# A change to a kernel

A Trainium2 kernel in Tile for eight cores. Each change is traced through the code before it is run; then its result is given, and at the end why.

## The inputs

From the reference program:

~~~python
kernel_name = 'mk_macaron_d1_jaxref_r4_95fe4b'
~~~

The reference program's inputs, by name, type and shape, before any split over the cores:

~~~text
L0_attn_x: bfloat16 [8, 1024, 256]
L0_attn_ln_g: bfloat16 [256]
L0_attn_ln_b: bfloat16 [256]
L0_attn_Wq: bfloat16 [256, 256]
L0_attn_bq: bfloat16 [256]
L0_attn_Wk: bfloat16 [256, 256]
L0_attn_bk: bfloat16 [256]
L0_attn_Wv: bfloat16 [256, 256]
L0_attn_bv: bfloat16 [256]
L0_attn_Wp: bfloat16 [256, 256]
L0_attn_Wo: bfloat16 [256, 256]
L0_attn_bo: bfloat16 [256]
L0_attn_u_bias: bfloat16 [16, 16]
L0_attn_v_bias: bfloat16 [16, 16]
L0_ffn_weight: bfloat16 [256, 256]
L0_ffn_aux_weight1: bfloat16 [256, 256]
L0_ffn_aux_weight2: bfloat16 [256, 256]
L0_ffn_bias: bfloat16 [256]
~~~

## The kernel

This version passes the check below.

~~~python
import math
import numpy as np
import concourse.bass as bass
from concourse import mybir
F32 = mybir.dt.float32
BF16 = mybir.dt.bfloat16
F16 = mybir.dt.float16
I32 = mybir.dt.int32
ALU = mybir.AluOpType
ACTF = mybir.ActivationFunctionType
AX = mybir.AxisListType
S = 1024
D = 256
H = 16
DH = 16
NF = 55
ROW_C = 2 * NF
ROW_SH = ROW_C + DH
NR = ROW_SH + 1
STAND_GAIN = 0.85
STAND_OFF = 31.0
EPS = 1e-5
def input_shard_spec():
    return {"L0_attn_x": (("core_a", "core_b", "hbm"), None, None)}
def _tables():
    w = np.exp(np.arange(0, D, 2) * (-math.log(10000.0) / D))
    m = np.arange(S)[:, None]
    pe = np.stack([np.sin(m * w), np.cos(m * w)], -1).reshape(S, D)
    nhi = 35
    nlo = NF - nhi
    lo = np.arange(nlo) / (nlo - 1) * w[nhi] * 1.05
    f = np.concatenate([w[:nhi], lo])
    def basis(t):
        t = np.asarray(t, np.float64)[:, None]
        return np.concatenate([np.cos(t * f), np.sin(t * f)], 1)
    B = basis(np.arange(S))
    u, s, vt = np.linalg.svd(B, full_matrices=False)
    X = vt.T @ ((s / (s**2 + 1e-6))[:, None] * (u.T @ pe))
    xt = np.zeros((D, 129))
    xt[:, : 2 * NF] = X.T
    xt[:, 128] = -(X.T @ basis([-1])[0])
    phi_l = np.zeros((128, S))
    phi_u = np.zeros((128, S))
    phi_l[: 2 * NF] = basis(np.arange(S) + S).T
    phi_u[: 2 * NF] = basis(np.arange(S)).T
    phi_l[ROW_SH] = phi_u[ROW_SH] = 1.0
    ctab = np.zeros((128, S))
    stab = np.zeros((128, S))
    r = (np.arange(S) + 1)[None, :] * f[:, None]
    ctab[: 2 * NF] = np.concatenate([np.cos(r), np.cos(r)])
    ctab[ROW_C:ROW_SH] = 1.0
    stab[: 2 * NF] = np.concatenate([-np.sin(r), np.sin(r)])
    sela = np.zeros((128, 128))
    for hl in range(8):
        for d in range(DH):
            sela[hl * DH + d, ROW_C + d] = 1.0
    bmask = np.kron(np.eye(8), np.ones((DH, 1)))
    jj, ii = np.arange(128)[:, None], np.arange(128)[None, :]
    m1 = (ii == jj - 1).astype(np.float64)
    return dict(
        xt=xt.astype(np.float16), phi_l=phi_l.astype(np.float16), phi_u=phi_u.astype(np.float16),
        ctab=ctab.astype(np.float16), stab=stab.astype(np.float16), sela=sela.astype(np.float32),
        bmask=bmask.astype(np.float32), m1=m1.astype(np.float16),
        mu=(ii < jj).astype(np.uint16), ident=np.eye(128).astype(np.float16),
        row0=(jj == 0).astype(np.float32),
    )
def kernel(tc, ins, outs):
    nc = tc.nc
    out = outs[0]
    ins = {k: v[(slice(None),) * len(v.shape)] for k, v in ins.items()}
    T = _tables()
    dram = {k: nc.inline_tensor(v, name="cst_" + k)[:, :] for k, v in T.items()}
    with tc.sbuf_pool(name="const", bufs=1) as cp, \
         tc.sbuf_pool(name="work", bufs=2) as wp, \
         tc.sbuf_pool(name="ev", bufs=1) as ep, \
         tc.sbuf_pool(name="lp", bufs=3) as lp, \
         tc.sbuf_pool(name="tp", bufs=3) as tp, \
         tc.sbuf_pool(name="pp", bufs=3) as pp, \
         tc.psum_pool(name="psc", bufs=2) as psc, \
         tc.psum_pool(name="psm", bufs=3) as psm, \
         tc.psum_pool(name="pacc", bufs=1) as pacc:
        def mtile(shape, dt=F32):
            return psm.tile(shape, dt, name="m", tag="m")
        x_sb = cp.tile([128, 8, D], BF16, name="x_sb")
        xv = ins["L0_attn_x"][0].rearrange("(t p) d -> p t d", p=128)
        for t in (4, 5, 6, 7, 0, 1, 2, 3):
            (nc.sync if t % 2 == 0 else nc.scalar).dma_start(out=x_sb[:, t, :], in_=xv[:, t, :])
        def wload(name, eng):
            w = cp.tile([128, 2, D], BF16, name="w_" + name)
            eng.dma_start(out=w[:], in_=ins[name].rearrange("(k p) n -> p k n", p=128))
            return w
        w0 = wload("L0_ffn_weight", nc.sync)
        w1 = wload("L0_ffn_aux_weight1", nc.scalar)
        w2 = wload("L0_ffn_aux_weight2", nc.sync)
        def cload(k, dt):
            a = T[k]
            tl = cp.tile(list(a.shape), dt, name="c_" + k)
            nc.gpsimd.dma_start(out=tl[:], in_=dram[k][:, :])
            return tl
        ident = cload("ident", F16)
        rows = cp.tile([1, 3, D], BF16, name="rows")
        for i, k in enumerate(("L0_ffn_bias", "L0_attn_bv", "L0_attn_bo")):
            nc.gpsimd.dma_start(out=rows[:, i, :], in_=ins[k].unsqueeze(0))
        vrow = cp.tile([12, 128], BF16, name="vrow")
        for i, k in enumerate(("L0_attn_ln_g", "L0_attn_ln_b", "L0_attn_bq", "L0_attn_bk")):
            nc.gpsimd.dma_start(out=vrow[2 * i : 2 * i + 2, :], in_=ins[k].rearrange("(k p) -> k p", p=128))
        nc.gpsimd.dma_start(out=vrow[8:10, :], in_=ins["L0_attn_v_bias"].rearrange("(k h) d -> k (h d)", k=2))
        nc.gpsimd.dma_start(out=vrow[10:12, :], in_=ins["L0_attn_u_bias"].rearrange("(k h) d -> k (h d)", k=2))
        uvr = cp.tile([16, 2, DH], BF16, name="uvr")
        nc.gpsimd.dma_start(out=uvr[:, 0, :], in_=ins["L0_attn_u_bias"][:, :])
        nc.gpsimd.dma_start(out=uvr[:, 1, :], in_=ins["L0_attn_v_bias"][:, :])
        wq = wload("L0_attn_Wq", nc.sync)
        wk = wload("L0_attn_Wk", nc.sync)
        wv = wload("L0_attn_Wv", nc.sync)
        wpp = wload("L0_attn_Wp", nc.sync)
        wo = wload("L0_attn_Wo", nc.sync)
        xt_sb = cp.tile([128, 2, 129], F16, name="xt_sb")
        nc.gpsimd.dma_start(out=xt_sb[:], in_=dram["xt"].rearrange("(k p) n -> p k n", p=128))
        bmask = cload("bmask", F32)
        sela = cload("sela", F32)
        ctab = cload("ctab", F16)
        stab = cload("stab", F16)
        m1 = cload("m1", F16)
        mu = cp.tile([128, 4, 128], mybir.dt.uint16, name="mu")
        for a in range(4):
            nc.gpsimd.dma_start(out=mu[:, a, :], in_=dram["mu"][:, :])
        row0 = cload("row0", F32)
        NK = 4
        KLU = [cp.tile([128, 2, S], F16, name=f"KLU{i}") for i in range(NK)]
        for i in range(NK):
            nc.sync.dma_start(out=KLU[i][:, 0, :], in_=dram["phi_l"][:, :])
            nc.sync.dma_start(out=KLU[i][:, 1, :], in_=dram["phi_u"][:, :])
        onesr = cp.tile([1, 128], BF16, name="onesr")
        nc.vector.memset(onesr[:], 1.0)
        identb = cp.tile([128, 128], BF16, name="identb")
        nc.vector.tensor_copy(out=identb[:], in_=ident[:])
        pt = mtile([128, 12], BF16)
        nc.tensor.transpose(pt[:], vrow[:], identb[0:12, 0:12])
        vcol = cp.tile([128, 12], F32, name="vcol")
        nc.vector.tensor_copy(out=vcol[:], in_=pt[:])
        G_, B_, BQ, BK, VB = (vcol[:, 2 * i : 2 * i + 2] for i in range(5))
        UB = vcol[:, 10:12]
        uvc = cp.tile([128, 2], F32, name="uvc")
        nc.vector.tensor_sub(out=uvc[:], in0=UB, in1=VB)
        bqv = cp.tile([128, 2], F32, name="bqv")
        nc.vector.tensor_add(out=bqv[:], in0=BQ, in1=VB)
        crf = cp.tile([16, DH], F32, name="crf")
        nc.vector.tensor_sub(out=crf[:], in0=uvr[:, 0, :], in1=uvr[:, 1, :])
        crr32 = cp.tile([16, 128], F32, name="crr32")
        nc.vector.memset(crr32[:], 0.0)
        nc.vector.tensor_copy(out=crr32[:, ROW_C : ROW_C + DH], in_=crf[:])
        ident32 = cp.tile([128, 128], F32, name="ident32")
        nc.vector.tensor_copy(out=ident32[:], in_=ident[:])
        pc = mtile([128, 16], F32)
        nc.tensor.transpose(pc[:], crr32[:], ident32[0:16, 0:16])
        crow = cp.tile([128, 16], F32, name="crow")
        nc.vector.tensor_copy(out=crow[:], in_=pc[:])
        w0T = cp.tile([128, 2, D], BF16, name="w0T")
        for a in range(2):
            pw = mtile([128, 2, 128], BF16)
            for k in range(2):
                nc.tensor.transpose(pw[:, k, :], w0[:, k, a * 128 : (a + 1) * 128], identb[:])
            nc.vector.tensor_copy(out=w0T[:, a, :], in_=pw[:].rearrange("p k n -> p (k n)"))
        def mm256(lhs, rhs, name):
            o = cp.tile([128, 2, D], BF16, name=name)
            for a in range(2):
                p = mtile([128, D])
                for k in range(2):
                    nc.tensor.matmul(p[:], lhsT=lhs[:, k, a * 128 : (a + 1) * 128], rhs=rhs[:, k, :], start=(k == 0), stop=(k == 1))
                nc.vector.tensor_copy(out=o[:, a, :], in_=p[:])
            return o
        w01T = mm256(w1, w0T, "w01T")
        wf = mm256(w01T, w2, "wf")
        GA = cp.tile([128, 2, 8, 128], F16, name="GA")
        wblk = cp.tile([128, 2, 8], F16, name="wblk")
        for kk in range(2):
            pg = mtile([128, 129])
            for k in range(2):
                nc.tensor.matmul(pg[:], lhsT=wpp[:, k, kk * 128 : (kk + 1) * 128], rhs=xt_sb[:, k, :], start=(k == 0), stop=(k == 1))
            ga = wp.tile([128, 128], F32, name="ga")
            gb = wp.tile([128, 1], F32, name="gb")
            nc.vector.tensor_add(out=ga[:], in0=pg[:, 0:128], in1=sela[:])
            nc.vector.tensor_copy(out=gb[:], in_=pg[:, 128:129])
            for hl in range(8):
                nc.gpsimd.tensor_scalar(out=GA[:, kk, hl, :], in0=ga[:], scalar1=bmask[:, hl : hl + 1], scalar2=None, op0=ALU.mult)
            nc.vector.tensor_scalar(out=wblk[:, kk, :], in0=bmask[:], scalar1=gb[:, 0:1], scalar2=None, op0=ALU.mult)
        def rsqrt(dst, var, n, a, b):
            v = wp.tile([128, n], F32, name=f"rv{n}")
            nc.vector.tensor_scalar(out=v[:], in0=var, scalar1=a, scalar2=b, op0=ALU.mult, op1=ALU.add)
            sh = wp.tile([128, n], I32, name=f"rs{n}")
            nc.vector.tensor_scalar(out=sh[:], in0=v[:].bitcast(I32), scalar1=1, scalar2=None, op0=ALU.logical_shift_right)
            y = wp.tile([128, n], F32, name=f"ry{n}")
            nc.vector.tensor_scalar(out=y[:].bitcast(I32), in0=sh[:], scalar1=-1.0, scalar2=float(0x5F3759DF), op0=ALU.mult, op1=ALU.add)
            tmp = wp.tile([128, n], F32, name=f"rt{n}")
            for it in range(3):
                nc.vector.tensor_mul(out=tmp[:], in0=y[:], in1=y[:])
                nc.vector.tensor_mul(out=tmp[:], in0=tmp[:], in1=v[:])
                nc.vector.tensor_scalar(out=tmp[:], in0=tmp[:], scalar1=-0.5, scalar2=1.5, op0=ALU.mult, op1=ALU.add)
                nc.vector.tensor_mul(out=(dst if it == 2 else y[:]), in0=y[:], in1=tmp[:])
        def stats(src, mv):
            st = wp.tile([128, 6], F32, name="bnst")
            nc.vector.bn_stats(out=st[:], in_=src)
            nc.vector.bn_aggr(out=mv, in_=st[:])
        def ffn(xhatT_src, p):
            for k in range(2):
                nc.tensor.matmul(p, lhsT=xhatT_src[:, k, :], rhs=wf[:, k, :], start=(k == 0), stop=False)
            nc.tensor.matmul(p, lhsT=onesr[:], rhs=rows[:, 0, :], start=False, stop=True)
        def transposed(src, idt, dt, name):
            p = mtile([128, 2, 128], dt)
            for k in range(2):
                nc.tensor.transpose(p[:, k, :], src[:, k * 128 : (k + 1) * 128], idt[:])
            o = wp.tile([128, 2, 128], dt, name=name)
            return p, o
        x1 = cp.tile([128, 8, D], F32, name="x1")
        xnT = cp.tile([128, 2, S + 1], F16, name="xnT")
        for half in (1, 0):
            ts = range(4 * half, 4 * half + 4)
            mv = wp.tile([128, 4, 2], F32, name="mv")
            rs = wp.tile([128, 4], F32, name="rs")
            for t in ts:
                stats(x_sb[:, t, :], mv[:, t % 4, :])
            rsqrt(rs[:], mv[:, :, 1], 4, 1.0, EPS)
            for t in ts:
                xh = wp.tile([128, D], BF16, name="xh")
                nc.vector.tensor_scalar(out=xh[:], in0=x_sb[:, t, :], scalar1=mv[:, t % 4, 0:1], scalar2=rs[:, t % 4 : t % 4 + 1], op0=ALU.subtract, op1=ALU.mult)
                p, xhT = transposed(xh, identb, BF16, "xhT")
                nc.scalar.copy(out=xhT[:], in_=p[:])
                ph = mtile([128, D])
                ffn(xhT, ph[:])
                th = wp.tile([128, D], F32, name="th")
                nc.scalar.activation(out=th[:], in_=ph[:], func=ACTF.Tanh)
                nc.vector.scalar_tensor_tensor(out=x1[:, t, :], in0=th[:], scalar=0.5, in1=x_sb[:, t, :], op0=ALU.mult, op1=ALU.add)
            mv2 = wp.tile([128, 4, 2], F32, name="mv2")
            rs2 = wp.tile([128, 4], F32, name="rs2")
            for t in ts:
                stats(x1[:, t, :], mv2[:, t % 4, :])
            rsqrt(rs2[:], mv2[:, :, 1], 4, 1.0 + EPS, EPS * EPS)
            for t in ts:
                xh = wp.tile([128, D], F16, name="xh2")
                nc.vector.tensor_scalar(out=xh[:], in0=x1[:, t, :], scalar1=mv2[:, t % 4, 0:1], scalar2=rs2[:, t % 4 : t % 4 + 1], op0=ALU.subtract, op1=ALU.mult)
                p = mtile([128, 2, 128], F16)
                for k in range(2):
                    nc.tensor.transpose(p[:, k, :], xh[:, k * 128 : (k + 1) * 128], ident[:])
                for k in range(2):
                    nc.scalar.activation(out=xnT[:, k, t * 128 : (t + 1) * 128], in_=p[:, k, :], func=ACTF.Identity, scale=G_[:, k : k + 1], bias=B_[:, k : k + 1])
        qvT = cp.tile([128, 2, S], F16, name="qvT")
        kT = cp.tile([128, 2, S], F16, name="kT")
        V = cp.tile([128, 8, H, DH + 1], BF16, name="V")
        nc.vector.memset(V[:].rearrange("p t h d -> p (t h d)"), 1.0)
        kmv = cp.tile([128, 2, 2], F32, name="kmv")
        krs = cp.tile([128, 2], F32, name="krs")
        kap = cp.tile([128, 2, H], F16, name="kap")
        nc.vector.memset(kap[:].rearrange("p a b -> p (a b)"), 0.0)
        mrow = cp.tile([H, S], F16, name="mrow")
        for half in (1, 0):
            sl = slice(half * 512, half * 512 + 512)
            pk = []
            for kk in range(2):
                p = mtile([128, 512])
                for k in range(2):
                    nc.tensor.matmul(p[:], lhsT=wk[:, k, kk * 128 : (kk + 1) * 128], rhs=xnT[:, k, sl], start=(k == 0), stop=(k == 1))
                if half == 1:
                    stats(p[:], kmv[:, kk, :])
                nc.vector.tensor_scalar(out=kT[:, kk, sl], in0=p[:], scalar1=kmv[:, kk, 0:1], scalar2=None, op0=ALU.subtract)
            if half == 1:
                rsqrt(krs[:], kmv[:, :, 1], 2, 1.0, 1e-12)
                nc.vector.tensor_mul(out=krs[:], in0=krs[:], in1=kmv[:, :, 1])
                for kk in range(2):
                    nc.vector.tensor_scalar(out=kap[:, kk, 8 * kk : 8 * kk + 8], in0=bmask[:], scalar1=krs[:, kk : kk + 1], scalar2=STAND_GAIN, op0=ALU.mult, op1=ALU.mult)
            pm = mtile([H, 512])
            for kk in range(2):
                p = mtile([128, 512])
                for k in range(2):
                    nc.tensor.matmul(p[:], lhsT=wq[:, k, kk * 128 : (kk + 1) * 128], rhs=xnT[:, k, sl], start=(k == 0), stop=(k == 1))
                nc.vector.tensor_scalar(out=qvT[:, kk, sl], in0=p[:], scalar1=bqv[:, kk : kk + 1], scalar2=None, op0=ALU.add)
                qa = wp.tile([128, 512], F16, name="qa")
                nc.scalar.activation(out=qa[:], in_=qvT[:, kk, sl], func=ACTF.Abs, bias=uvc[:, kk : kk + 1])
                nc.tensor.matmul(pm[:], lhsT=kap[:, kk, :], rhs=qa[:], start=(kk == 0), stop=(kk == 1))
            nc.vector.tensor_scalar(out=mrow[:, sl], in0=pm[:], scalar1=-1.0, scalar2=-4.0 * STAND_OFF, op0=ALU.mult, op1=ALU.add)
            for t in range(4 * half, 4 * half + 4):
                p = mtile([128, D])
                for k in range(2):
                    nc.tensor.matmul(p[:], lhsT=xnT[:, k, t * 128 : (t + 1) * 128], rhs=wv[:, k, :], start=(k == 0), stop=False)
                nc.tensor.matmul(p[:], lhsT=onesr[:], rhs=rows[:, 1, :], start=False, stop=True)
                nc.vector.tensor_copy(out=V[:, t, :, 0:DH], in_=p[:].rearrange("p (h d) -> p h d", h=H))
        pe_ = mtile([128, 8, H])
        for J in range(8):
            for kk in range(2):
                nc.tensor.matmul(pe_[:, J, kk * 8 : kk * 8 + 8], lhsT=qvT[:, kk, J * 128 : (J + 1) * 128], rhs=wblk[:, kk, :], start=(J == 0 and kk == 0), stop=True, skip_group_check=True)
        ne = cp.tile([128, 8, H], F16, name="ne")
        nc.vector.tensor_copy(out=ne[:], in_=pe_[:])
        ec = cp.tile([128, 8, H], F16, name="ec")
        nc.vector.tensor_scalar(out=ec[:], in0=pe_[:], scalar1=row0[:, 0:1], scalar2=None, op0=ALU.mult)
        zs = cp.tile([128, H], F16, name="zs")
        nc.vector.memset(zs[:], 0.0)
        CH = ((4, 4), (0, 4))
        cstate = {}
        class Unit:
            pass
        units = []
        for ci, (I0, n) in enumerate(CH):
            for h in range(H):
                u = Unit()
                u.ci, u.I0, u.n, u.h, u.kk, u.hl = ci, I0, n, h, h // 8, h % 8
                u.idx = len(units)
                u.sl = slice(I0 * 128, (I0 + n) * 128)
                runs = []
                for J in range(8):
                    jd = min(max(J - I0, 0), n)
                    if jd > 0:
                        runs.append((J, 1, 0, jd))
                    lo = jd + 1 if 0 <= J - I0 < n else jd
                    if lo < n:
                        runs.append((J, 0, lo, n))
                u.tiles, pos = [], 0
                for J, up, x0, x1_ in runs:
                    while x0 < x1_:
                        b = pos % 4
                        w = min(x1_ - x0, 4 - b)
                        if pos % 8 == 0:
                            u.tiles.append([])
                        u.tiles[-1].append((J, up, x0, w, pos % 8, n + pos))
                        pos += w
                        x0 += w
                units.append(u)
        def chunk(ci):
            if ci not in cstate:
                c = Unit()
                I0, n = CH[ci]
                c.HO = wp.tile([128, 4, D], F16, name="HO")
                c.groups = {}
                cstate[ci] = c
            return cstate[ci]
        def prep(u):
            c = chunk(u.ci)
            W = u.n * 128
            g = u.h // 4
            if g not in c.groups:
                LA = lp.tile([128, 4, 514], F16, name="LA")
                UA = lp.tile([128, 4, 512], F16, name="UA")
                nc.gpsimd.dma_start(out=LA[ROW_SH : ROW_SH + 1, :, 0:W], in_=mrow[4 * g : 4 * g + 4, u.sl])
                nc.gpsimd.dma_start(out=UA[ROW_SH : ROW_SH + 1, :, 0:W], in_=mrow[4 * g : 4 * g + 4, u.sl])
                c.groups[g] = (LA, UA)
            LA, UA = c.groups[g]
            u.L, u.U = LA[:, u.h % 4, :], UA[:, u.h % 4, :]
            L, U, h = u.L, u.U, u.h
            pa = mtile([128, 512])
            nc.tensor.matmul(pa[:, 0:W], lhsT=GA[:, u.kk, u.hl, :], rhs=qvT[:, u.kk, u.sl], start=True, stop=True)
            u.ta = tp.tile([128, 512], F16, name="ta")
            u.tb = tp.tile([128, 512], F16, name="tb")
            nc.vector.tensor_scalar(out=u.ta[:, 0:W], in0=pa[:, 0:W], scalar1=crow[:, h : h + 1], scalar2=None, op0=ALU.add)
            nc.sync.dma_start(out=u.tb[0:NF, 0:W], in_=u.ta[NF:ROW_C, 0:W])
            nc.sync.dma_start(out=u.tb[NF:ROW_C, 0:W], in_=u.ta[0:NF, 0:W])
            nc.vector.tensor_mul(out=L[0:ROW_SH, 0:W], in0=u.ta[0:ROW_SH, 0:W], in1=ctab[0:ROW_SH, u.sl])
            nc.gpsimd.tensor_copy(out=L[0:ROW_SH, W : W + 1], in_=zs[0:ROW_SH, h : h + 1])
            u.dg = tp.tile([128, 4, 128], F16, name="dg")
            nc.gpsimd.tensor_tensor(out=u.dg[:, 0 : u.n, :], in0=m1[:].unsqueeze(1).to_broadcast([128, u.n, 128]), in1=ne[:, u.I0 : u.I0 + u.n, h : h + 1].to_broadcast([128, u.n, 128]), op=ALU.mult)
        def prep2(u):
            L, U, W, h = u.L, u.U, u.n * 128, u.h
            u.K = KLU[u.idx % NK]
            par = slice(u.hl * DH, u.hl * DH + DH)
            nc.sync.dma_start(out=u.K[ROW_C : ROW_C + DH, :, :], in_=kT[par, u.kk, :].unsqueeze(1).to_broadcast([DH, 2, S]))
            nc.vector.tensor_mul(out=u.tb[0:ROW_C, 0:W], in0=u.tb[0:ROW_C, 0:W], in1=stab[0:ROW_C, u.sl])
            nc.vector.tensor_add(out=L[0:ROW_C, 0:W], in0=L[0:ROW_C, 0:W], in1=u.tb[0:ROW_C, 0:W])
            nc.sync.dma_start(out=U[0:ROW_C, 0:W], in_=L[0:ROW_C, 1 : W + 1])
            nc.sync.dma_start(out=U[ROW_C:ROW_SH, 0:W], in_=L[ROW_C:ROW_SH, 0:W])
            if u.ci + 1 < len(CH):
                nc.gpsimd.tensor_copy(out=zs[0:ROW_SH, h : h + 1], in_=L[0:ROW_SH, 0:1])
        def diag_up(u):
            n = u.n
            u.uw = mtile([128, 4, 128])
            for jd in range(n):
                J = u.I0 + jd
                nc.tensor.matmul(u.uw[:, jd, :], lhsT=u.K[0:NR, 1, J * 128 : (J + 1) * 128], rhs=u.U[0:NR, jd * 128 : (jd + 1) * 128], start=(jd == 0), stop=True, skip_group_check=True)
            nc.vector.tensor_add(out=u.uw[:, 0:n, :], in0=u.uw[:, 0:n, :], in1=u.dg[:, 0:n, :])
        def diag_lo(u):
            n = u.n
            u.dw = mtile([128, 4, 128])
            for jd in range(n):
                J = u.I0 + jd
                nc.tensor.matmul(u.dw[:, jd, :], lhsT=u.K[0:NR, 0, J * 128 : (J + 1) * 128], rhs=u.L[0:NR, jd * 128 : (jd + 1) * 128], start=(jd == 0), stop=True, skip_group_check=True)
            nc.vector.copy_predicated(u.dw[:, 0:n, :], mu[:, 0:n, :], u.uw[:, 0:n, :])
            u.P = pp.tile([128, 32, 128], BF16, name="P")
        def diag_exp(u):
            nc.scalar.activation(out=u.P[:, 0 : u.n, :], in_=u.dw[:, 0 : u.n, :], func=ACTF.Exp, scale=0.25)
            return (u, [(u.I0 + jd, jd, jd) for jd in range(u.n)], True, False)
        def score(u, k):
            sc = psc.tile([128, 8, 128], F32, name="sc")
            seen = set()
            pv = []
            for J, up, x0, w, pos, slot in u.tiles[k]:
                b = pos // 4
                o = sc[:, pos : pos + w, :].rearrange("p a b -> p (a b)")
                rhs = (u.U if up else u.L)[0:NR, x0 * 128 : (x0 + w) * 128]
                corr = up and x0 <= J - 1 - u.I0 < x0 + w
                nc.tensor.matmul(o, lhsT=u.K[0:NR, up, J * 128 : (J + 1) * 128], rhs=rhs, start=b not in seen, stop=not corr, skip_group_check=True)
                seen.add(b)
                if corr:
                    nc.tensor.matmul(o[:, w * 128 - 1 : w * 128], lhsT=ident[:], rhs=ec[:, J, u.h : u.h + 1], start=False, stop=True, skip_group_check=True)
                pv += [(J, x0 + i, slot + i) for i in range(w)]
            nb = sum(t[3] for t in u.tiles[k])
            s0 = u.tiles[k][0][5]
            nc.scalar.activation(out=u.P[:, s0 : s0 + nb, :], in_=sc[:, 0:nb, :], func=ACTF.Exp, scale=0.25)
            return (u, pv, False, k == len(u.tiles) - 1)
        def pv_mm(item):
            u, blocks, first, last = item
            if first:
                u.acc = pacc.tile([128, 4, DH + 1], F32, name="acc")
            for q, (J, it, slot) in enumerate(blocks):
                nc.tensor.matmul(u.acc[:, it, :], lhsT=u.P[:, slot, :], rhs=V[:, J, u.h, :], start=(first and q == 0), stop=last, skip_group_check=True)
            if last:
                n, h = u.n, u.h
                rec = wp.tile([128, 4, 1], F32, name="rec")
                nc.vector.reciprocal(out=rec[:, 0:n, :], in_=u.acc[:, 0:n, DH : DH + 1])
                nc.vector.tensor_mul(out=cstate[u.ci].HO[:, 0:n, h * DH : (h + 1) * DH], in0=u.acc[:, 0:n, 0:DH], in1=rec[:, 0:n, :].to_broadcast([128, n, DH]))
                if h == H - 1:
                    work.extend(tail(u.ci))
        def tail(ci):
            I0, n = CH[ci]
            HO = cstate[ci].HO
            x2 = wp.tile([128, 4, D], F32, name="x2")
            mv = wp.tile([128, 4, 2], F32, name="mv")
            rs = wp.tile([128, 4], F32, name="rs")
            yt = wp.tile([128, 4, D], BF16, name="yt")
            st = {}
            def t1(it):
                p = mtile([128, 2, 128], F16)
                for k in range(2):
                    nc.tensor.transpose(p[:, k, :], HO[:, it, k * 128 : (k + 1) * 128], ident[:])
                st[it] = wp.tile([128, 2, 128], F16, name="hT")
                nc.vector.tensor_copy(out=st[it][:], in_=p[:])
            def t2(it):
                hT = st[it]
                po = mtile([128, D])
                for k in range(2):
                    nc.tensor.matmul(po[:], lhsT=hT[:, k, :], rhs=wo[:, k, :], start=(k == 0), stop=False)
                nc.tensor.matmul(po[:], lhsT=onesr[:], rhs=rows[:, 2, :], start=False, stop=True)
                nc.vector.tensor_add(out=x2[:, it, :], in0=po[:], in1=x1[:, I0 + it, :])
                stats(x2[:, it, :], mv[:, it, :])
            def t3():
                rsqrt(rs[:, 0:n], mv[:, 0:n, 1], n, 1.0, EPS)
            def t4(it):
                xh = wp.tile([128, D], BF16, name="xh")
                nc.vector.tensor_scalar(out=xh[:], in0=x2[:, it, :], scalar1=mv[:, it, 0:1], scalar2=rs[:, it : it + 1], op0=ALU.subtract, op1=ALU.mult)
                p, xhT = transposed(xh, identb, BF16, "xhT")
                nc.vector.tensor_copy(out=xhT[:], in_=p[:])
                st[it] = xhT
            def t5(it):
                ph = mtile([128, D])
                ffn(st[it], ph[:])
                th = wp.tile([128, D], F32, name="th")
                nc.scalar.activation(out=th[:], in_=ph[:], func=ACTF.Tanh)
                nc.vector.scalar_tensor_tensor(out=yt[:, it, :], in0=th[:], scalar=0.5, in1=x2[:, it, :], op0=ALU.mult, op1=ALU.add)
            def t6():
                every = ep.tile([128, 8, 4 * D], BF16, name="every")
                ev = every[:, :, 0 : n * D]
                with tc.collective(replica_groups=[list(range(8))], shared_outs=[ev], sems=1) as cc:
                    (recv,) = cc.sems
                    cc.remote_dma_broadcast_einops(ev, yt[:, 0:n, :].rearrange("p t d -> p (t d)"), remote_sem=recv, repeat="R p f -> S p R f")
                    cc.wait_inc(recv, 16, acquire=[ev])
                for r in range(8):
                    nc.sync.dma_start(
                        out=out[r, I0 * 128 : (I0 + n) * 128, :].rearrange("(t p) d -> p t d", p=128),
                        in_=ev[:, r, :].rearrange("p (t d) -> p t d", t=n))
            f = []
            for it in range(n):
                f.append(lambda it=it: t1(it))
                f.append(lambda it=it: t2(it))
            f.append(t3)
            for it in range(n):
                f.append(lambda it=it: t4(it))
                f.append(lambda it=it: t5(it))
            f.append(t6)
            return f
        work = []
        lag = []
        E = mybir.EngineType
        with tc.manual_schedule(engines={E.PE, E.Activation, E.DVE}):
            N = len(units)
            for i in range(4):
                prep(units[i])
                if i:
                    prep2(units[i - 1])
            diag_up(units[0])
            diag_lo(units[0])
            lag.append(diag_exp(units[0]))
            for i, u in enumerate(units):
                K = len(u.tiles)
                for k in range(K):
                    lag.append(score(u, k))
                    if k == 0 and i + 1 < N:
                        diag_up(units[i + 1])
                    if k == 1 and i + 1 < N:
                        diag_lo(units[i + 1])
                    if k == 2 and i + 4 < N:
                        prep(units[i + 4])
                    if k == 3 and i + 3 < N:
                        prep2(units[i + 3])
                    if k == K - 1 and i + 1 < N:
                        lag.append(diag_exp(units[i + 1]))
                    while len(lag) > (3 if k == K - 1 else 2):
                        pv_mm(lag.pop(0))
                    if k >= 2 and work:
                        work.pop(0)()
            while lag:
                pv_mm(lag.pop(0))
            while work:
                work.pop(0)()
~~~

## The check

Each version is built for the chip and then run in the instruction-level simulator with its race detector on. The run must end, and the outputs must be finite and agree with the reference within bounds. A version can fail by a data race, a semaphore race, a deadlock, NaN or inf, wrong values, a read of memory that it has not written, or a refusal by the build. The simulator fills memory that was never written with NaN and refuses most reads of bytes that still belong to an earlier tile. Tile gives a tile its slot at its first write; tiles of one tag take their slots in the order in which the code first writes them, while other ready work may be reordered; a deadlock over slots is found when the kernel is built.

## Change 1, to the kernel above

~~~diff
--- before.py
+++ after.py
@@ -184,19 +184,20 @@
             for hl in range(8):
                 nc.gpsimd.tensor_scalar(out=GA[:, kk, hl, :], in0=ga[:], scalar1=bmask[:, hl : hl + 1], scalar2=None, op0=ALU.mult)
             nc.vector.tensor_scalar(out=wblk[:, kk, :], in0=bmask[:], scalar1=gb[:, 0:1], scalar2=None, op0=ALU.mult)
-        def rsqrt(dst, var, n, a, b):
+        def rsqrt(dst, var, n, a, b, eng=None):
+            eng = eng or nc.vector
             v = wp.tile([128, n], F32, name=f"rv{n}")
-            nc.vector.tensor_scalar(out=v[:], in0=var, scalar1=a, scalar2=b, op0=ALU.mult, op1=ALU.add)
+            eng.tensor_scalar(out=v[:], in0=var, scalar1=a, scalar2=b, op0=ALU.mult, op1=ALU.add)
             sh = wp.tile([128, n], I32, name=f"rs{n}")
-            nc.vector.tensor_scalar(out=sh[:], in0=v[:].bitcast(I32), scalar1=1, scalar2=None, op0=ALU.logical_shift_right)
+            eng.tensor_scalar(out=sh[:], in0=v[:].bitcast(I32), scalar1=1, scalar2=None, op0=ALU.logical_shift_right)
             y = wp.tile([128, n], F32, name=f"ry{n}")
-            nc.vector.tensor_scalar(out=y[:].bitcast(I32), in0=sh[:], scalar1=-1.0, scalar2=float(0x5F3759DF), op0=ALU.mult, op1=ALU.add)
+            eng.tensor_scalar(out=y[:].bitcast(I32), in0=sh[:], scalar1=-1.0, scalar2=float(0x5F3759DF), op0=ALU.mult, op1=ALU.add)
             tmp = wp.tile([128, n], F32, name=f"rt{n}")
-            for it in range(3):
-                nc.vector.tensor_mul(out=tmp[:], in0=y[:], in1=y[:])
-                nc.vector.tensor_mul(out=tmp[:], in0=tmp[:], in1=v[:])
-                nc.vector.tensor_scalar(out=tmp[:], in0=tmp[:], scalar1=-0.5, scalar2=1.5, op0=ALU.mult, op1=ALU.add)
-                nc.vector.tensor_mul(out=(dst if it == 2 else y[:]), in0=y[:], in1=tmp[:])
+            for it in range(2):
+                eng.tensor_mul(out=tmp[:], in0=y[:], in1=y[:])
+                eng.tensor_mul(out=tmp[:], in0=tmp[:], in1=v[:])
+                eng.tensor_scalar(out=tmp[:], in0=tmp[:], scalar1=-0.5, scalar2=1.5, op0=ALU.mult, op1=ALU.add)
+                eng.tensor_mul(out=(dst if it == 1 else y[:]), in0=y[:], in1=tmp[:])
         def stats(src, mv):
             st = wp.tile([128, 6], F32, name="bnst")
             nc.vector.bn_stats(out=st[:], in_=src)
@@ -361,7 +362,7 @@
             par = slice(u.hl * DH, u.hl * DH + DH)
             nc.sync.dma_start(out=u.K[ROW_C : ROW_C + DH, :, :], in_=kT[par, u.kk, :].unsqueeze(1).to_broadcast([DH, 2, S]))
             nc.vector.tensor_mul(out=u.tb[0:ROW_C, 0:W], in0=u.tb[0:ROW_C, 0:W], in1=stab[0:ROW_C, u.sl])
-            nc.vector.tensor_add(out=L[0:ROW_C, 0:W], in0=L[0:ROW_C, 0:W], in1=u.tb[0:ROW_C, 0:W])
+            nc.gpsimd.tensor_add(out=L[0:ROW_C, 0:W], in0=L[0:ROW_C, 0:W], in1=u.tb[0:ROW_C, 0:W])
             nc.sync.dma_start(out=U[0:ROW_C, 0:W], in_=L[0:ROW_C, 1 : W + 1])
             nc.sync.dma_start(out=U[ROW_C:ROW_SH, 0:W], in_=L[ROW_C:ROW_SH, 0:W])
             if u.ci + 1 < len(CH):
@@ -417,6 +418,7 @@
                     work.extend(tail(u.ci))
         def tail(ci):
             I0, n = CH[ci]
+            last = ci == len(CH) - 1
             HO = cstate[ci].HO
             x2 = wp.tile([128, 4, D], F32, name="x2")
             mv = wp.tile([128, 4, 2], F32, name="mv")
@@ -438,7 +440,7 @@
                 nc.vector.tensor_add(out=x2[:, it, :], in0=po[:], in1=x1[:, I0 + it, :])
                 stats(x2[:, it, :], mv[:, it, :])
             def t3():
-                rsqrt(rs[:, 0:n], mv[:, 0:n, 1], n, 1.0, EPS)
+                rsqrt(rs[:, 0:n], mv[:, 0:n, 1], n, 1.0, EPS, nc.vector if last else nc.gpsimd)
             def t4(it):
                 xh = wp.tile([128, D], BF16, name="xh")
                 nc.vector.tensor_scalar(out=xh[:], in0=x2[:, it, :], scalar1=mv[:, it, 0:1], scalar2=rs[:, it : it + 1], op0=ALU.subtract, op1=ALU.mult)
@@ -490,17 +492,23 @@
                     lag.append(score(u, k))
                     if k == 0 and i + 1 < N:
                         diag_up(units[i + 1])
-                    if k == 1 and i + 1 < N:
-                        diag_lo(units[i + 1])
-                    if k == 2 and i + 4 < N:
-                        prep(units[i + 4])
-                    if k == 3 and i + 3 < N:
-                        prep2(units[i + 3])
-                    if k == K - 1 and i + 1 < N:
-                        lag.append(diag_exp(units[i + 1]))
-                    while len(lag) > (3 if k == K - 1 else 2):
+                    if k == 1:
+                        while lag[0][0] is not u:
+                            pv_mm(lag.pop(0))
+                        if i + 1 < N:
+                            diag_lo(units[i + 1])
+                    if k == 2:
                         pv_mm(lag.pop(0))
-                    if k >= 2 and work:
+                        if i + 4 < N:
+                            prep(units[i + 4])
+                        pv_mm(lag.pop(0))
+                    if k == 3:
+                        pv_mm(lag.pop(0))
+                        if i + 3 < N:
+                            prep2(units[i + 3])
+                        if i + 1 < N:
+                            lag.append(diag_exp(units[i + 1]))
+                    if work and (k == 3 or (k == 1 and i % 2 == 0)):
                         work.pop(0)()
             while lag:
                 pv_mm(lag.pop(0))
~~~

### Trace

1. The diff, in order.
 - `rsqrt` gains `eng`, defaulting to `nc.vector`, and runs two Newton trips instead of three. The tags `rv{n}`, `rs{n}`, `ry{n}`, `rt{n}` stay the same.
 - `prep2`: the add into `L[0:ROW_C, 0:W]` moves from Vector to GpSimd.
 - `tail` gains a local `last`. `t3` runs `rsqrt` on GpSimd for chunk 0 and on Vector for chunk 1.
 - The main loop moves the `pv_mm` pops, places `diag_exp` at k == 3, and pops `work` at k == 3 and, for even i, at k == 1. This touches `psc` (2 buffers of 2 banks), `psm` (3 banks), `pacc` (1 bank) and `pp`.

2. Newton trips. The destination test becomes `it == 1`, which is the last trip of `range(2)`, so `dst` is written exactly once. Is the result accurate enough? The magic seed has a relative error of about 3.4e-2. One trip squares it times 1.5, giving about 1.75e-3, and the second gives about 4.7e-6. The fp32 arithmetic on an integer near 1.6e9 adds a seed error of some hundred units in the last place, far below the seed error itself. The results feed bf16 and fp16 tiles, whose rounding is much coarser. `krs` enters only the stand-in maximum in `mrow`, where a shift of a few parts per million changes nothing visible.

3. `rsqrt` on GpSimd. `rs`, `mv`, `v`, `sh`, `y` and `tmp` all come from `wp`, an SBUF pool, so the Trainium skill's rule that GpSimd cannot touch PSUM is met. `tensor_scalar` with `ALU.mult` already runs on GpSimd in the `GA` loop. New there are the logical shift on an int32 view, the multiply-adds with float scalars (in fp32, and one in int32), and `tensor_mul` in fp32. Does the shift see raw bits? The call has an int32 input and output with scalar 1. The skill describes raw-bit mode for Vector and does not say whether GpSimd accepts a scalar shift, so this remains a legality risk. For the multiply-add, the GpSimd page says the ordinary elementwise path computes in fp32, which matches the Vector arithmetic assumed in step 2.

4. Is the chain ordered? `stats` writes `mv` on Vector, GpSimd reads it, and `t4` reads `rs` on Vector. All are tracked tiles, so semaphores follow the accesses. Successive GpSimd operations use the same 128 partitions, hence each core reads what it wrote.

5. The moved add. Its operands are fp16 SBUF views, partitions 0 to 109, `L` and `u.tb`. The preceding writers are Vector multiplications into `L` and `tb`; following readers are the first of the two DMAs into `U`, the copy `zs[0:ROW_SH, h : h + 1]` and the PE. Could the `zs` copy see the old `L`? It reads partitions 0 to 125, column 0, which take in the add's 0 to 109, on the same engine, with the dependence recorded by tile. The column `W` written in `prep` lies outside `0:W`. For chunk 1, `prep(units[16 + h])` comes after `prep2(units[h])` in code order, so the `zs` value is the updated one.

6. How many tiles has a unit? For I0 = 4, J = 0..3 give 4 blocks each, J = 4 gives 3, J = 5 gives 1 + 2, J = 6 gives 2 + 1, J = 7 gives 3: 28. For I0 = 0, J = 0..3 give 3 each and J = 4..7 give 4 each: 28. Tiles hold 8, 8, 8, 4 blocks, so K = 4 always, and k == 3 is the last tile.

7. `lag`, first trip. It starts as [D0]. k=0: [D0,S0]. k=1: [D0,S0,S1]; `lag[0][0]` is unit 0, no pop. k=2: [D0,S0,S1,S2], pops D0 and S0. k=3: [S1,S2,S3], pops S1, then appends D1: [S2,S3,D1].
 Middle trip: k=0 adds S0', and at k=1 S1' is added and S2, S3 are popped until D1 heads the list. Then k=2 pops D1 and S0'. The same state recurs.
 Last trip, i = 31: no D is appended, [S2,S3] remain, and the final `while lag` pops them. Every item is consumed once in order, and the k=1 loop ends because an item of `u` is always present.

8. Does `acc` with one buffer block? The old unit's last item and its `reciprocal` and `tensor_mul` are written at k=1. The new `acc` is first written by D at k=2. PE waits for Vector operations that come earlier in program order, so there is no cycle.

9. `sc` has two slots. At k=2, `score` needs the slot of k=0, whose `Exp` was already issued; that `Exp` does not depend on the delayed PV matmuls. Its `P` slot was obtained by `diag_exp` a unit earlier. `P` for i+1 is first written at i, k=3; three slots cover units i−1, i and i+1, and unit i−1 finished at i, k=1.

10. `psm` has three slots. `uw` (k=0) is released by `copy_predicated` at k=1. `dw` lives until `diag_exp` at k=3. In between come at most one work tile at k=1 and `pa` at k=2, so even with `dw` held the others fit and each is released by an operation in its own function. The k=3 work tile follows `diag_exp`. No wait points forward.

11. Unit buffers. `dg` for i+4 is written at k=2, after `diag_up(i+1)` at k=0 read the oldest of its three slots. `K` for i+3 shares its tensor with unit i−1, whose scores are all issued. `prep2(i+3)` at k=3 still precedes `diag_up(i+3)` at i+2. `tb` lives until the GpSimd add, which waits on nothing later than its own `prep2`.

12. `work`. Chunk 0's tail has 8 + 1 + 8 + 1 = 18 items, added at i = 16, k = 1. Pops from there: 16 at k=3 and 8 at k=1, 24 in all, so it drains before chunk 1's tail is added after the loop. `HO` is complete by then, since the `tensor_mul` for h = 15 precedes `work.extend`. The collective code is unaltered, with chunk 0's call before chunk 1's.

13. Weighing. No counted order, slot or index fails. The riskiest new access is GpSimd's rewrite of `L` between Vector, DMA and PE; `nc.sync.dma_start(out=U[0:ROW_C, 0:W], in_=L[0:ROW_C, 1 : W + 1])` comes after it on a tracked tile and closes it. The leftover doubt is the GpSimd shift in `t3`, whose legality the Trainium skill does not say. The forecast is a pass.

Verdict before the run: it passes the check (chance of passing: 77 in 100).

### Result

The version was refused by the build.

~~~text
AssertionError: tensor_scalar on nc.gpsimd: op0=logical_shift_right and op1=bypass must each be one of bypass, add, subtract, mult, max, min, is_equal, is_gt, is_ge, is_le, is_lt, the Pool engine's TENSOR_SCALAR op set (neuron-cc: NCC_IXCG966 "Instruction engine check failed (Pool)"; a bit-vector op pair is a Vector-engine-only form there, NCC_IBIR766). not_equal and the bit-vector ops run on nc.vector.tensor_scalar; divide, pow, mod and abs_max on neither engine's tensor_scalar
~~~

## Trying a fix

Step 3 names the logical shift as the legality risk. The message confirms it: with `nc.gpsimd` passed by chunk 0's `t3`, `op0=logical_shift_right` is outside Pool's TENSOR_SCALAR set. Only that operation must run on `nc.vector`; the other operations may stay on `eng`.

~~~diff
--- before.py
+++ after.py
@@ -190,5 +190,5 @@
             eng.tensor_scalar(out=v[:], in0=var, scalar1=a, scalar2=b, op0=ALU.mult, op1=ALU.add)
             sh = wp.tile([128, n], I32, name=f"rs{n}")
-            eng.tensor_scalar(out=sh[:], in0=v[:].bitcast(I32), scalar1=1, scalar2=None, op0=ALU.logical_shift_right)
+            nc.vector.tensor_scalar(out=sh[:], in0=v[:].bitcast(I32), scalar1=1, scalar2=None, op0=ALU.logical_shift_right)
             y = wp.tile([128, n], F32, name=f"ry{n}")
             eng.tensor_scalar(out=y[:].bitcast(I32), in0=sh[:], scalar1=-1.0, scalar2=float(0x5F3759DF), op0=ALU.mult, op1=ALU.add)
~~~

The other `tensor_scalar` calls in `rsqrt` use `mult` and `add`, both in the printed set. Vector now waits for GpSimd's `v`, and GpSimd for Vector's `sh`; both are tracked tiles and every wait points to earlier code, so no cycle forms. The remaining risk is GpSimd's int32 multiply-add or `tensor_mul` being refused, or a second fault hidden in the reordered loop. A pass is more likely. Chance of passing: 84 in 100.

The patched version passed the check.

The run confirms that the build takes the patched version and that it meets the check; it was not run on a chip. The patch cures the fault for the check: the shift really moves to Vector. It gives up one GpSimd instruction of chunk 0's `rsqrt` and adds two handoffs between the engines. The other operations stay on GpSimd, and no other printed line issues a shift there.

## Why change 1 failed

The deciding rule comes from the message: on `nc.gpsimd` each op of a `tensor_scalar` has to belong to Pool's own set of arithmetic and comparison ops, and bit-vector ops run on `nc.vector`. Before the change every line of `rsqrt` named `nc.vector`, so the shift never met that rule. The callers that keep the default `eng` are still on Vector.

On a chip. The build refuses this version, so no program exists and nothing reaches a chip.

The trace in hindsight. Step 3 went wrong. It reached the exact instruction, "New there are the logical shift on an int32 view", called it "a legality risk", then left it open; step 13 reduced it to "leftover doubt" and forecast a pass. The only support for `tensor_scalar` on GpSimd was the `GA` loop, which shows `ALU.mult` alone. The Trainium skill's page on DVE scalar operands describes shifts in raw-bit mode as Vector behaviour, and the printed kernel issues no other bit op on GpSimd. That should have weighed more, though the exact op list comes from the message.

The other operations that step 3 lists as new on GpSimd, the multiply-adds and `tensor_mul`, proved harmless: the patched version keeps them there for chunk 0 and passes.

Step 10 holds: `copy_predicated` at k=1 is the last reader of `uw` and comes before the work tile, so until `diag_exp` at most `dw`, one work tile and `pa` need the three slots. The patched version keeps that schedule.

The counts in steps 6, 7 and 12 hold: 28 blocks, K = 4, 18 items against 24 pops.

To carry over. When a helper written for `nc.vector` gains an engine argument, check every op inside it against the target engine's own op set; a shift in `tensor_scalar` is refused on `nc.gpsimd`, though `mult` and `add` are accepted.
